# A change to a kernel

A Trainium2 kernel in Tile for eight cores. Each change is traced through the code before it is run; then its result is given, and at the end why.

## The inputs

From the reference program:

~~~python
kernel_name = 'mk_xattn_ffn_d1_seqx_r4_150a1f'
~~~

The reference program's inputs, by name, type and shape, before any split over the cores:

~~~text
x: bfloat16 [16, 256, 512]
ctx_1024: bfloat16 [16, 256, 256]
L0_xattn_Wq: bfloat16 [512, 512]
L0_xattn_bq: bfloat16 [512]
L0_xattn_Wk: bfloat16 [256, 512]
L0_xattn_bk: bfloat16 [512]
L0_xattn_Wv: bfloat16 [256, 512]
L0_xattn_bv: bfloat16 [512]
L0_xattn_Wkv_dca: bfloat16 [256, 1024]
L0_xattn_bkv_dca: bfloat16 [1024]
L0_xattn_qn_w: bfloat16 [32]
L0_xattn_qn_b: bfloat16 [32]
L0_xattn_kn_w: bfloat16 [32]
L0_xattn_kn_b: bfloat16 [32]
L0_xattn_kn_dca_w: bfloat16 [32]
L0_xattn_kn_dca_b: bfloat16 [32]
L0_xattn_Wo: bfloat16 [512, 512]
L0_xattn_bo: bfloat16 [512]
L0_ffn_gate_W: bfloat16 [6, 512]
L0_ffn_W1: bfloat16 [6, 512, 352]
L0_ffn_b1: bfloat16 [6, 352]
L0_ffn_W2: bfloat16 [6, 352, 512]
L0_ffn_b2: bfloat16 [6, 512]
~~~

## The kernel

This version passes the check below. Lines that stand in the diff are not repeated here, as marked.

~~~python
import ml_dtypes
import numpy as np
import concourse.bass as bass
from concourse import mybir
BF = mybir.dt.bfloat16
F32 = mybir.dt.float32
I32 = mybir.dt.int32
U32 = mybir.dt.uint32
ALU = mybir.AluOpType
ACTF = mybir.ActivationFunctionType
AX = mybir.AxisListType
ET = mybir.EngineType
P = 128
KEYS = 240
KT = 120
SCALE = 32 ** -0.5
SAFE = 70.0
def input_shard_spec():
    return {
        "x": (("core_a", "core_b", "hbm"), None, None),
        "ctx_1024": (("core_a", "core_b", "hbm"), None, None),
    }
def _consts():
    p = np.arange(P)
    ident = np.eye(P)
    cen = ident - (p[:, None] // 32 == p[None, :] // 32) / 32.0
    kmask = (p[:, None] // 32 == np.arange(4)[None, :]) * 1.0
    mask8 = (p[:, None] // 16 == np.arange(8)[None, :]) * 1.0
    iota6 = np.tile(np.arange(6.0), (P, 1))
    ind = np.zeros((P, 4, P))
    for c in range(4):
        ind[p, c, 4 * c + p // 32] = 1 / 32.0
# ... lines 33 to 59 stand in the diff
        tc.tile_pool(name="a", bufs=1) as ap,
        tc.tile_pool(name="t", bufs=3) as tp,
        tc.tile_pool(name="ps", bufs=1, space=bass.MemoryType.PSUM) as pp,
    ):
        def psum(tag, shape, dtype=F32):
            return pp.tile(shape, dtype, tag=tag, name=tag, bufs={"mm": 2, "st": 2, "pv": 2}[tag])
        x_sb = ap.tile([P, 4, 512], BF, name="x_sb")
        y_sb = ap.tile([P, 4, 256], BF, name="y_sb")
        xf = ins["x"][:, :, :].flatten_outer_dims().rearrange("(t p) d -> p t d", p=P)
        yf = ins["ctx_1024"][:, :, :].flatten_outer_dims().rearrange("(t p) d -> p t d", p=P)
        csa = wp.tile([P, ca.shape[1]], BF, name="csa")
        csb = wp.tile([P, cb.shape[1]], BF, name="csb")
        wq = wp.tile([P, 4, 512], BF, name="wq")
# ... lines 73 to 158 stand in the diff
        dve.tensor_reduce(out=lo[:], in_=prod[:, :, 0], axis=AX.X, op=ALU.min)
        nlo = sm([1, 2], "nlo")
        dve.tensor_scalar(out=nlo[:], in0=lo[:], scalar1=-1.0, scalar2=None, op0=ALU.mult)
        amax = sm([1, 2], "amax")
        dve.tensor_tensor(out=amax[:], in0=hi[:], in1=nlo[:], op=ALU.max)
        bb = sm([1, 2], "bb")
        dve.tensor_reduce(out=bb[:], in_=prod[:, :, 1], axis=AX.X, op=ALU.add)
        nbb = sm([1, 2], "nbb")
        dve.tensor_scalar(out=nbb[:], in0=bb[:], scalar1=-1.0, scalar2=None, op0=ALU.mult)
        abb = sm([1, 2], "abb")
        dve.tensor_tensor(out=abb[:], in0=bb[:], in1=nbb[:], op=ALU.max)
        t0 = sm([1, 2], "t0")
        dve.tensor_scalar(out=t0[:], in0=amax[:], scalar1=-32.0 * SCALE, scalar2=SAFE, op0=ALU.mult, op1=ALU.add)
        t1 = sm([1, 2], "t1")
        dve.tensor_scalar(out=t1[:], in0=abb[:], scalar1=-SCALE, scalar2=None, op0=ALU.mult)
        t2 = sm([1, 2], "t2")
        dve.tensor_tensor(out=t2[:], in0=t0[:], in1=t1[:], op=ALU.add)
        t3 = sm([1, 2], "t3")
        dve.tensor_scalar(out=t3[:], in0=t2[:], scalar1=0.0, scalar2=None, op0=ALU.max)
        room = sm([1, 2], "room")
        dve.tensor_tensor(out=room[:], in0=t3[:], in1=t3[:], op=ALU.mult)
        sqv = sm([1, 2, 2, 32], "sqv")
        dve.tensor_tensor(out=sqv[:], in0=prod[:, :, 2:4], in1=prod[:, :, 2:4], op=ALU.mult)
        mix = sm([1, 2], "mix")
        dve.tensor_reduce(out=mix[:], in_=sqv[:].rearrange("p g n d -> p g (n d)"), axis=AX.X, op=ALU.add)
        mix2 = sm([1, 2], "mix2")
        dve.tensor_scalar(out=mix2[:], in0=mix[:], scalar1=64.0 * SCALE * SCALE, scalar2=None, op0=ALU.mult)
        safe = sm([1, 2], "safe")
        dve.tensor_tensor(out=safe[:], in0=mix2[:], in1=room[:], op=ALU.is_le)
        both = sm([1, 1], "both")
# ... lines 189 to 295 stand in the diff
                for k in range(2):
                    pe.matmul(vps[:], lhsT=yT[:, k, b * 256 + kt * KT: b * 256 + (kt + 1) * KT],
                              rhs=wkv_h[:, k, :, 1, :], start=k == 0, stop=k == 1)
                act.copy(out=v_sb[:, b, kt, :, 0:32], in_=vps[:].rearrange("p (h d) -> p h d", d=32))
        vd = ap.tile([P, 2, 2, 8, 33], BF, name="vd")
        yrep = ap.tile([P, 2, 2, 8, 16], BF, name="yrep")
        for b in range(2):
            pool.tensor_copy(out=yrep[:, b], in_=yTd[:, :, b, 240:256].unsqueeze(2).to_broadcast([P, 2, 8, 16]))
            vps = psum("mm", [P, 512])
            for k in range(2):
                pe.matmul(vps[:], lhsT=yrep[:, b, k].rearrange("p r k -> p (r k)"), rhs=wd[:, k, 512:1024],
                          start=k == 0, stop=k == 1)
            for half in range(2):
                dve.tensor_tensor(out=vd[:, b, half, :, 0:32],
                                  in0=vps[:, half * 256:(half + 1) * 256].rearrange("p (h d) -> p h d", d=32),
                                  in1=mask8.unsqueeze(2).to_broadcast([P, 8, 32]), op=ALU.mult)
                pool.tensor_copy(out=vd[:, b, half, :, 32], in_=mask8)
        ok = nc.values_load(safe_i[:], engines=[ET.PE, ET.DVE], min_val=0, max_val=1)
        with tc.If(ok < 1):
            for b in range(2):
# ... lines 316 to 326 stand in the diff
                    for c in range(4):
                        pe.matmul(sps[:, 4 * c:4 * c + 4].rearrange("p j k -> p (j k)"),
                                  lhsT=qT[:, c, q0 + qt * 128:q0 + (qt + 1) * 128],
                                  rhs=kdb[:, b, c, 64 * (c % 2):64 * (c % 2) + 64], start=True, stop=True)
                    dm = tp.tile([P, 16], BF, tag="dm", name="dm")
                    dve.tensor_reduce(out=dm[:], in_=sps[:], axis=AX.X, op=ALU.max)
                    dve.tensor_copy(out=mp[:, b, qt, :, 4:8].rearrange("p j c -> p c j"),
                                    in_=dm[:].rearrange("p (c j) -> p c j", c=4))
                tps = psum("mm", [P, 2, 128], BF)
                for qt in range(2):
                    pe.transpose(tps[:, qt], mp[:, b, qt].rearrange("p j c -> p (j c)"), ident)
                dve.tensor_scalar(out=nmT[:, b], in0=tps[:].rearrange("p a b -> p (a b)"), scalar1=-1.0, scalar2=None,
                                  op0=ALU.mult)
        gps = psum("pv", [P, 4, 8], BF)
        for k in range(4):
            pe.transpose(gps[:, k, 0:6], gw[:, k * 128:(k + 1) * 128], ident[0:6, 0:6])
        gwT = wp.tile([P, 4, 6], F32, name="gwT")
        dve.tensor_copy(out=gwT[:], in_=gps[:, :, 0:6])
        bps = psum("pv", [P, 18], BF)
        pe.transpose(bps[:], b1rows[:], ident[0:18, 0:18])
# ... lines 347 to 353 stand in the diff
            for half in range(2):
                for par in range(2):
                    c = 2 * half + par
                    pe.matmul(sd[:, half], lhsT=kdb[:, b, c], rhs=qT[:, c, q0:q0 + 256], start=par == 0, stop=False)
                pe.matmul(sd[:, half], lhsT=seld[:, half], rhs=nmT[:, b], start=False, stop=True)
            act.activation(out=pdT[:], in_=sd[:], func=ACTF.Exp)
            ctx = ap.tile([P, 2, 512], BF, tag="ctx", name="ctx", bufs=2)
            ctd = ap.tile([P, 2, 512], BF, tag="ctd", name="ctd", bufs=2)
            def normalise(ps, dst):
                rd = tp.tile([P, 8], F32, tag="rd", name="rd")
                dve.reciprocal(out=rd[:], in_=ps[:, :, 32])
                dve.tensor_tensor(out=dst.rearrange("p (h d) -> p h d", d=32),
                                  in0=ps[:, :, 0:32], in1=rd[:].unsqueeze(2).to_broadcast([P, 8, 32]), op=ALU.mult)
            for half in range(2):
                for qt in range(2):
                    dps = psum("mm", [P, 8, 33])
# ... lines 370 to 402 stand in the diff
                for qt in range(2):
                    o = cps[:, qt * 128:(qt + 1) * 128]
                    pe.matmul(o, lhsT=ctd[:, qt, c * 128:(c + 1) * 128], rhs=ident, start=True, stop=False)
                    pe.matmul(o, lhsT=ctx[:, qt, c * 128:(c + 1) * 128], rhs=ident, start=False, stop=True)
                dve.tensor_scalar(out=ctxT[:, c], in0=cps[:], scalar1=cvf[:, c:c + 1], scalar2=None, op0=ALU.add)
            x2 = ap.tile([P, 2, 512], BF, tag="x2", name="x2", bufs=2)
            xn2 = ap.tile([P, 2, 512], BF, tag="xn2", name="xn2", bufs=2)
            for qt in range(2):
                ops = psum("mm", [P, 512])
                pe.matmul(ops[:], lhsT=ident, rhs=x_sb[:, 2 * b + qt], start=True, stop=False)
                pe.matmul(ops[:], lhsT=inv128[:], rhs=bo_b[:], start=False, stop=False)
# ... lines 414 to 420 stand in the diff
                    pe.matmul(gps[:, k:k + 1], lhsT=xn2[:, qt, k * 128:(k + 1) * 128], rhs=ones[:, 0:1],
                              start=qt == 0, stop=qt == 1)
            gm = tp.tile([P, 4, 128], F32, tag="gm", name="gm")
            dve.tensor_scalar(out=gm[:], in0=gps[:].unsqueeze(2).to_broadcast([P, 4, 128]), scalar1=1.0 / 256,
                              scalar2=None, op0=ALU.mult)
            lps = psum("pv", [P, 6])
            for k in range(4):
                pe.matmul(lps[:], lhsT=gm[:, k], rhs=gwT[:, k], start=k == 0, stop=k == 3)
            def gt(shape, name, dt=F32):
                return tp.tile(shape, dt, tag=name, name=name, bufs=2)
            lg = gt([P, 8], "lg")
            pool.memset(lg[:, 6:8], -1e30)
            dve.tensor_copy(out=lg[:, 0:6], in_=lps[:])
            top = gt([P, 8], "top")
            dve.max(out=top[:], in_=lg[:])
            idx = gt([P, 8], "idx", U32)
            dve.max_index(out=idx[:], in_max=top[:], in_values=lg[:])
# ... lines 438 to 450 stand in the diff
            dve.tensor_tensor(out=oh[:], in0=iota6.unsqueeze(1).to_broadcast([P, 2, 6]),
                              in1=idf[:].unsqueeze(2).to_broadcast([P, 2, 6]), op=ALU.is_equal)
            bsel = gt([P, 2, 3, 6], "bsel")
            for k2 in range(2):
                dve.tensor_tensor(out=bsel[:, k2], in0=b1c[:], in1=oh[:, k2].unsqueeze(1).to_broadcast([P, 3, 6]),
                                  op=ALU.mult)
            b1s = gt([P, 2, 3], "b1s")
            dve.tensor_reduce(out=b1s[:].rearrange("p k f -> p (k f)"), in_=bsel[:].rearrange("p k f e -> p (k f) e"),
                              axis=AX.X, op=ALU.add)
            gv = gt([P, 6], "gv")
            dve.tensor_scalar(out=gv[:], in0=oh[:, 0], scalar1=g[:, 0:1], scalar2=None, op0=ALU.mult)
            dve.scalar_tensor_tensor(out=gvp[:, b, 0:6], in0=oh[:, 1], scalar=g[:, 1:2], in1=gv[:], op0=ALU.mult,
                                     op1=ALU.add)
            Gp = psum("pv", [P, 128])
            pe.matmul(Gp[:], lhsT=gvp[:, b], rhs=inv128[:], start=True, stop=True)
            G = gt([P, 128], "G", BF)
            dve.tensor_copy(out=G[:], in_=Gp[:])
            xn2T = ap.tile([P, 4, 256], BF, tag="xn2T", name="xn2T", bufs=2)
            tps = psum("mm", [P, 4, 256], BF)
            for k in range(4):
# ... lines 471 to 489 stand in the diff
                pe.matmul(fps[:], lhsT=ident, rhs=x2[:, qt], start=True, stop=False)
                pe.matmul(fps[:], lhsT=G[:], rhs=b2[:], start=False, stop=False)
                for k2 in range(2):
                    for f in range(3):
                        pe.matmul(fps[:], lhsT=hT[:, b, k2, f, qt * 128:(qt + 1) * 128],
                                  rhs=w2f[:, bass.ds(eid[k2] * 1536 + f * 512, 512)],
                                  start=False, stop=k2 == 1 and f == 2)
                act.copy(out=mine[:, qt], in_=fps[:])
            with tc.collective(replica_groups=[list(range(8))], shared_outs=[every[:, b]], sems=1) as cc:
                (recv,) = cc.sems
                cc.remote_dma_broadcast_einops(
                    every[:, b].rearrange("p r t d -> p r (t d)"), mine[:].rearrange("p t d -> p (t d)"),
                    remote_sem=recv, repeat="R p f -> S p R f")
                cc.wait_inc(recv, 16, acquire=[every[:, b]])
            ov = out[:, :, :].rearrange("(r b) (t p) d -> b p r t d", b=2, p=P)
# ... lines 505 to 507 stand in the diff
~~~

## The check

Each version is built for the chip and then run in the instruction-level simulator with its race detector on. The run must end, and the outputs must be finite and agree with the reference within bounds. A version can fail by a data race, a semaphore race, a deadlock, NaN or inf, wrong values, a read of memory that it has not written, or a refusal by the build. The simulator fills memory that was never written with NaN and refuses most reads of bytes that still belong to an earlier tile. Tile gives a tile its slot at its first write; tiles of one tag take their slots in the order in which the code first writes them, while other ready work may be reordered; a deadlock over slots is found when the kernel is built.

## Change 1, to the kernel above

~~~diff
--- before.py
+++ after.py
@@ -33,27 +33,33 @@
     hb = np.zeros((P, 512))
     cc = np.arange(512)
     hb[cc // 32, cc] = 1.0
-    sel = np.zeros((P, 4, KT))
-    for c in range(4):
-        sel[p % 32 == c, c, :] = 1.0
     seld = np.zeros((P, 2, P))
     for half in range(2):
         for par in range(2):
             for j in range(4):
                 seld[32 * j + 4 + 2 * half + par, half, par * 64 + j * 16: par * 64 + j * 16 + 16] = 1.0
-    first = [ident, cen, kmask, mask8, iota6]
-    second = [ind.reshape(P, 512), hb, sel.reshape(P, 480), seld.reshape(P, 256)]
+    perm = np.zeros((2, 2, P, P))
+    for m in range(P):
+        j, d = m // 32, m % 32
+        for two in range(2):
+            perm[two, j // 2, (j % 2) * 64 + two * 32 + d, m] = 1.0
+    rep = (p[:, None] == p[None, :] % 32) * 1.0
+    bcst = [cen, perm[0, 0] @ cen, perm[0, 1] @ cen, perm[1, 0], perm[1, 1], rep]
+    first = [ident, kmask, mask8, iota6] + bcst
+    second = [ind.reshape(P, 512), hb]
+    third = [seld.reshape(P, 256)]
     def cat(parts):
         offs = np.cumsum([0] + [a.shape[1] for a in parts])
         return np.concatenate(parts, 1).astype(ml_dtypes.bfloat16), [int(o) for o in offs]
-    return cat(first), cat(second)
+    return cat(first), cat(second), cat(third)
 def kernel(tc, ins, outs):
     nc = tc.nc
     out = outs[0]
     pe, act, dve, pool, sp = nc.tensor, nc.scalar, nc.vector, nc.gpsimd, nc.sync
-    (ca, oa), (cb, ob) = _consts()
+    (ca, oa), (cb, ob), (cc_, oc) = _consts()
     ctab_a = nc.inline_tensor(ca, name="ctab_a")
     ctab_b = nc.inline_tensor(cb, name="ctab_b")
+    ctab_c = nc.inline_tensor(cc_, name="ctab_c")
     W = {k.split("_", 2)[2]: v for k, v in ins.items() if k.startswith("L0")}
     with (
         tc.tile_pool(name="w", bufs=1) as wp,
@@ -73,86 +79,197 @@
         wkv = wp.tile([P, 2, 1024], BF, name="wkv")
         wd = wp.tile([P, 2, 1024], BF, name="wd")
         wo = wp.tile([P, 4, 512], BF, name="wo")
-        rows = wp.tile([32, P], BF, name="rows")
+        csc = wp.tile([P, cc_.shape[1]], BF, name="csc")
+        rows = wp.tile([26, P], BF, name="rows")
+        dve.memset(rows[:], 0.0)
         sp.dma_start(out=y_sb[:], in_=yf)
         act.dma_start(out=csa[:], in_=ctab_a[:, :])
         sp.dma_start(out=wkv[:, :, 0:512], in_=W["Wk"][:, :].rearrange("(k p) n -> p k n", p=P))
-        act.dma_start(out=wkv[:, :, 512:1024], in_=W["Wv"][:, :].rearrange("(k p) n -> p k n", p=P))
+        NORM = ("kn_w", "kn_b", "qn_w", "qn_b", "kn_dca_w", "kn_dca_b")
+        pool.dma_start(out=rows[0:4], in_=W["bk"][:].rearrange("(c p) -> c p", p=P))
+        pool.dma_start(out=rows[4:8], in_=W["bv"][:].rearrange("(c p) -> c p", p=P))
+        pool.dma_start(out=rows[8:12], in_=W["bq"][:].rearrange("(c p) -> c p", p=P))
+        pool.dma_start(out=rows[12:20], in_=W["bkv_dca"][:].rearrange("(c p) -> c p", p=P))
+        for n, nm in enumerate(NORM):
+            (act if n < 4 else pool).dma_start(out=rows[20 + n:21 + n, 0:32], in_=W[nm][:].unsqueeze(0))
         sp.dma_start(out=x_sb[:], in_=xf)
         act.dma_start(out=wq[:], in_=W["Wq"][:, :].rearrange("(k p) n -> p k n", p=P))
         sp.dma_start(out=csb[:], in_=ctab_b[:, :])
+        act.dma_start(out=wkv[:, :, 512:1024], in_=W["Wv"][:, :].rearrange("(k p) n -> p k n", p=P))
+        sp.dma_start(out=csc[:], in_=ctab_c[:, :])
         act.dma_start(out=wd[:], in_=W["Wkv_dca"][:, :].rearrange("(k p) n -> p k n", p=P))
-        for n, nm in enumerate(("bk", "bv")):
-            for two in range(2):
-                o = 4 + 4 * two + 2 * n
-                pool.dma_start(out=rows[o:o + 2].rearrange("c (j d) -> c j d", j=4),
-                               in_=W[nm][:].rearrange("(c j two d) -> two c j d", c=2, j=4, two=2)[two])
-        NORM = ("kn_w", "kn_b", "qn_w", "qn_b", "kn_dca_w", "kn_dca_b")
-        nrow = wp.tile([1, 6, 32], BF, name="nrow")
-        for n, nm in enumerate(NORM):
-            pool.dma_start(out=rows[20 + n:21 + n].rearrange("p (j d) -> p j d", j=4),
-                           in_=W[nm][:].unsqueeze(0).unsqueeze(0).to_broadcast([1, 4, 32]))
-        pool.dma_start(out=rows[0:4], in_=W["bq"][:].rearrange("(c p) -> c p", p=P))
-        pool.dma_start(out=rows[12:20], in_=W["bkv_dca"][:].rearrange("(c p) -> c p", p=P))
-        for n, nm in enumerate(NORM):
-            sp.dma_start(out=nrow[:, n], in_=W[nm][:].unsqueeze(0))
         sp.dma_start(out=wo[:], in_=W["Wo"][:, :].rearrange("(k p) n -> p k n", p=P))
         w1 = wp.tile([P, 6, 4, 352], BF, name="w1")
         w2 = wp.tile([P, 6, 3, 512], BF, name="w2")
-        pool.memset(w2[96:128, :, 2], 0.0)
+        dve.memset(w2[96:128, :, 2], 0.0)
         b1rows = wp.tile([18, P], BF, name="b1rows")
-        pool.memset(b1rows[:], 0.0)
+        dve.memset(b1rows[:], 0.0)
         b2 = wp.tile([P, 512], BF, name="b2")
-        pool.memset(b2[:], 0.0)
+        dve.memset(b2[:], 0.0)
         gw = wp.tile([6, 512], BF, name="gw")
         bo_b = wp.tile([P, 512], BF, name="bo_b")
-        pool.dma_start(out=gw[:], in_=W["gate_W"][:, :])
+        sp.dma_start(out=gw[:], in_=W["gate_W"][:, :])
         for f in range(3):
             fw = 128 if f < 2 else 96
-            pool.dma_start(out=b1rows[6 * f:6 * f + 6, 0:fw], in_=W["b1"][:, f * 128:f * 128 + fw])
-        pool.dma_start(out=b2[0:6], in_=W["b2"][:, :])
-        pool.dma_start(out=bo_b[:], in_=W["bo"][:].unsqueeze(0).to_broadcast([P, 512]))
-        sp.dma_start(out=w1[:].rearrange("p e k f -> p (e k) f"),
-                     in_=W["W1"][:, :, :].rearrange("e (k p) f -> p (e k) f", p=P))
+            sp.dma_start(out=b1rows[6 * f:6 * f + 6, 0:fw], in_=W["b1"][:, f * 128:f * 128 + fw])
+        sp.dma_start(out=b2[0:6], in_=W["b2"][:, :])
+        sp.dma_start(out=bo_b[:], in_=W["bo"][:].unsqueeze(0).to_broadcast([P, 512]))
+        for h in range(2):
+            sp.dma_start(out=w1[:, 3 * h:3 * h + 3].rearrange("p e k f -> p (e k) f"),
+                         in_=W["W1"][3 * h:3 * h + 3].rearrange("e (k p) f -> p (e k) f", p=P))
         for f in range(3):
             fw = 128 if f < 2 else 96
             sp.dma_start(out=w2[0:fw, :, f], in_=W["W2"][:, f * 128:f * 128 + fw].rearrange("e p n -> p e n"))
-        ident, cen, kmask, mask8, iota6 = (csa[:, oa[i]:oa[i + 1]] for i in range(5))
+        ident, kmask, mask8, iota6, cen, pk0, pk1, pv0, pv1, repm = (csa[:, oa[i]:oa[i + 1]] for i in range(10))
         ind = csb[:, ob[0]:ob[1]].rearrange("p (c m) -> p c m", c=4)
         hb = csb[:, ob[1]:ob[2]]
-        sel = csb[:, ob[2]:ob[3]].rearrange("p (c m) -> p c m", c=4)
-        seld = csb[:, ob[3]:ob[4]].rearrange("p (c m) -> p c m", c=2)
+        seld = csc[:, oc[0]:oc[1]].rearrange("p (c m) -> p c m", c=2)
         act.preload_act_table_set("natural_log_exp_and_others")
-        eps5 = wp.tile([P, 1], F32, name="eps5")
-        pool.memset(eps5[:], 1e-5)
         eps6 = wp.tile([P, 1], F32, name="eps6")
-        pool.memset(eps6[:], 1e-6)
+        dve.memset(eps6[:], 1e-6)
+        mhalf = wp.tile([P, 2], F32, name="mhalf")
+        dve.memset(mhalf[:], -0.5)
         ones = wp.tile([P, 128], BF, name="ones")
-        pool.memset(ones[:], 1.0)
+        dve.memset(ones[:], 1.0)
         inv128 = wp.tile([P, 128], BF, name="inv128")
-        pool.memset(inv128[:], 1.0 / 128)
+        dve.memset(inv128[:], 1.0 / 128)
         kdb = ap.tile([P, 2, 4, 128], BF, name="kdb")
-        pool.memset(kdb[:], 0.0)
+        dve.memset(kdb[:], 0.0)
         mp = ap.tile([P, 2, 2, 4, 32], BF, name="mp")
-        pool.memset(mp[:], 0.0)
+        dve.memset(mp[:], 0.0)
         nmT = ap.tile([P, 2, 256], BF, name="nmT")
-        pool.memset(nmT[:], 0.0)
+        dve.memset(nmT[:], 0.0)
         v_sb = ap.tile([KT, 2, 2, 16, 33], BF, name="v_sb")
-        pool.memset(v_sb[:, :, :, :, 32:33], 1.0)
+        dve.memset(v_sb[:, :, :, :, 32:33], 1.0)
         hT = ap.tile([P, 2, 2, 3, 256], BF, name="hT")
-        pool.memset(hT[96:128, :, :, 2], 0.0)
+        dve.memset(hT[96:128, :, :, 2], 0.0)
         gvp = ap.tile([P, 2, 128], BF, name="gvp")
-        pool.memset(gvp[:], 0.0)
+        dve.memset(gvp[:], 0.0)
         def sm(shape, name, dt=F32):
             return wp.tile(shape, dt, name=name)
+        yT = ap.tile([P, 2, 512], BF, name="yT")
+        for k in range(2):
+            tps = psum("mm", [P, 512], BF)
+            for t in range(4):
+                pe.transpose(tps[:, t * 128:(t + 1) * 128], y_sb[:, t, k * 128:(k + 1) * 128], ident)
+            act.copy(out=yT[:, k], in_=tps[:])
+        yTd = yT[:].rearrange("p k (b s) -> p k b s", b=2)
+        wkv_h = wkv[:].rearrange("p k (h two d) -> p k h two d", two=2, d=32)
+        def centred(name, nk, view):
+            mean = sm([P, nk, 16], name + "m")
+            t = wp.tile([P, nk, 512], BF, name=name)
+            for k in range(nk):
+                dve.tensor_reduce(out=mean[:, k], in_=view(k), axis=AX.X, op=ALU.add)
+            m2 = sm([P, nk, 16], name + "n")
+            dve.tensor_scalar(out=m2[:], in0=mean[:], scalar1=1 / 32.0, scalar2=None, op0=ALU.mult)
+            for k in range(nk):
+                (pool if k % 2 == 0 else dve).tensor_tensor(out=t[:, k].rearrange("p (h d) -> p h d", d=32), in0=view(k),
+                                   in1=m2[:, k].unsqueeze(2).to_broadcast([P, 16, 32]), op=ALU.subtract)
+            return t
+        wkc = centred("wkc", 2, lambda k: wkv_h[:, k, :, 0, :])
+        cps = psum("pv", [P, 26], BF)
+        pe.transpose(cps[:], rows[:], ident[0:26, 0:26])
+        colb = wp.tile([P, 26], BF, name="colb")
+        dve.tensor_copy(out=colb[:], in_=cps[:])
+        kvc = colb[:, 0:8].rearrange("p (c two) -> p two c", two=2)
+        ccp = psum("pv", [P, 26])
+        for par in range(2):
+            pe.matmul(ccp[:, 0:4], lhsT=(pk0, pk1)[par], rhs=kvc[:, par], start=par == 0, stop=par == 1)
+        for par in range(2):
+            pe.matmul(ccp[:, 4:8], lhsT=(pv0, pv1)[par], rhs=kvc[:, par], start=par == 0, stop=par == 1)
+        pe.matmul(ccp[:, 8:16], lhsT=cen, rhs=colb[:, 8:16], start=True, stop=True)
+        pe.matmul(ccp[:, 20:26], lhsT=repm, rhs=colb[:, 20:26], start=True, stop=True)
+        ccen = wp.tile([P, 16], F32, name="ccen")
+        dve.tensor_copy(out=ccen[:], in_=ccp[:, 0:16])
+        ncol = wp.tile([P, 6], F32, name="ncol")
+        dve.tensor_copy(out=ncol[:], in_=ccp[:, 20:26])
+        nq = wp.tile([P, 2], F32, name="nq")
+        dve.tensor_scalar(out=nq[:], in0=ncol[:, 2:4], scalar1=SCALE, scalar2=None, op0=ALU.mult)
+        nkm = wp.tile([P, 2, 4], F32, name="nkm")
+        dve.tensor_tensor(out=nkm[:], in0=ncol[:, 0:2].unsqueeze(2).to_broadcast([P, 2, 4]),
+                          in1=kmask.unsqueeze(1).to_broadcast([P, 2, 4]), op=ALU.mult)
+        cvf = wp.tile([P, 4], F32, name="cvf")
+        dve.tensor_tensor(out=cvf[:], in0=ccen[:, 4:8], in1=colb[:, 16:20], op=ALU.add)
+        def layernorm(srcs, stat_srcs, dsts, eps):
+            n = len(srcs)
+            mv = tp.tile([P, n, 2], F32, tag="bmv", name="bmv")
+            for i, s in enumerate(stat_srcs):
+                st = tp.tile([P, 6], F32, tag="bst", name="bst")
+                dve.bn_stats(out=st[:], in_=s)
+                dve.bn_aggr(out=mv[:, i], in_=st[:])
+            ve = tp.tile([P, n], F32, tag="lnv", name="lnv")
+            dve.tensor_scalar(out=ve[:], in0=mv[:, :, 1], scalar1=eps, scalar2=None, op0=ALU.add)
+            rs = tp.tile([P, n], F32, tag="lnr", name="lnr")
+            pool.tensor_tensor(out=rs[:], in0=ve[:], in1=mhalf[:, 0:n], op=ALU.pow)
+            for i, s in enumerate(srcs):
+                dve.tensor_scalar(out=dsts[i], in0=s, scalar1=mv[:, i, 0:1], scalar2=rs[:, i:i + 1],
+                                  op0=ALU.subtract, op1=ALU.mult)
+        xn = ap.tile([P, 4, 512], BF, name="xn")
+        for t in (0, 2):
+            ss = [x_sb[:, t], x_sb[:, t + 1]]
+            layernorm(ss, ss, [xn[:, t], xn[:, t + 1]], 1e-5)
+        def project(put, ncols, lhsT, nk, rhs, cbias, sfx):
+            ce = [psum("st", [P, 2, 512]) for _ in range(2)]
+            vps = psum("pv", [P, ncols])
+            for c in range(4):
+                t = ce[c // 2][:, c % 2, 0:ncols]
+                for k in range(nk):
+                    pe.matmul(t, lhsT=lhsT[:, k, c * 128:(c + 1) * 128], rhs=rhs(k), start=k == 0, stop=k == nk - 1)
+                sq = tp.tile([P, ncols], BF, tag="sq" + sfx, name="sq")
+                act.activation(out=sq[:], in_=t, func=ACTF.Square, bias=cbias(c))
+                pe.matmul(vps[:], lhsT=ind[:, c], rhs=sq[:], start=c == 0, stop=c == 3)
+            ln = tp.tile([P, ncols], F32, tag="hl" + sfx, name="hl", bufs=2)
+            rs = tp.tile([P, ncols], BF, tag="hr" + sfx, name="hr", bufs=2)
+            act.activation(out=ln[:], in_=vps[:], func=ACTF.Ln, bias=eps6[:])
+            act.activation(out=rs[:], in_=ln[:], func=ACTF.Exp, scale=-0.5)
+            for c in range(4):
+                rps = psum("mm", [P, ncols])
+                pe.matmul(rps[:], lhsT=hb[:, c * 128:(c + 1) * 128], rhs=rs[:], start=True, stop=True)
+                tmp = tp.tile([P, ncols], BF, tag="nt" + sfx, name="nt")
+                dve.scalar_tensor_tensor(out=tmp[:], in0=ce[c // 2][:, c % 2, 0:ncols], scalar=cbias(c),
+                                         in1=rps[:], op0=ALU.add, op1=ALU.mult)
+                put(c, tmp[:])
+        def affine(dst, wcol, bcol):
+            def put(c, t):
+                dve.tensor_scalar(out=dst[:, c], in0=t, scalar1=wcol, scalar2=bcol, op0=ALU.mult, op1=ALU.add)
+            return put
+        kz = ap.tile([P, 16, 512], BF, name="kz")
+        def put_k(c, t):
+            for j in range(4):
+                dve.tensor_scalar(out=kz[:, 4 * c + j], in0=t, scalar1=nkm[:, 0, j:j + 1], scalar2=nkm[:, 1, j:j + 1],
+                                  op0=ALU.mult, op1=ALU.add)
+        project(put_k, 512, wkc, 2, lambda k: yT[:, k], lambda c: ccen[:, c:c + 1], "")
+        wqc = centred("wqc", 4, lambda k: wq[:, k].rearrange("p (h d) -> p h d", d=32))
+        xT = ap.tile([P, 4, 512], BF, name="xT")
+        for k in range(4):
+            tps = psum("mm", [P, 512], BF)
+            for t in range(4):
+                pe.transpose(tps[:, t * 128:(t + 1) * 128], xn[:, t, k * 128:(k + 1) * 128], ident)
+            dve.tensor_copy(out=xT[:, k], in_=tps[:])
+        qT = ap.tile([P, 4, 512], BF, name="qT")
+        project(affine(qT, nq[:, 0:1], nq[:, 1:2]), 512, wqc, 4, lambda k: xT[:, k], lambda c: ccen[:, 8 + c:9 + c], "")
+        wdc = centred("wdc", 2, lambda k: wd[:, k, 0:512].rearrange("p (h d) -> p h d", d=32))
+        kdT = ap.tile([P, 4, 32], BF, name="kdT")
+        project(affine(kdT, ncol[:, 4:5], ncol[:, 5:6]), 32, wdc, 2, lambda k: yTd[:, k, :, 240:256],
+                lambda c: ccen[:, 12 + c:13 + c], "d")
+        for b in range(2):
+            for c in range(4):
+                o = 64 * (c % 2)
+                pool.tensor_tensor(
+                    out=kdb[:, b, c, o:o + 64].rearrange("p (j k) -> p j k", j=4),
+                    in0=kdT[:, c, b * 16:(b + 1) * 16].unsqueeze(1).to_broadcast([P, 4, 16]),
+                    in1=kmask.unsqueeze(2).to_broadcast([P, 4, 16]), op=ALU.mult)
+        pcol = sm([P, 2, 4], "pcol", BF)
+        for i, g in enumerate((0, 4)):
+            dve.tensor_tensor(out=pcol[:, i, 0:2], in0=ncol[:, g:g + 2], in1=ncol[:, 2:4], op=ALU.mult)
+            dve.tensor_tensor(out=pcol[:, i, 2:3], in0=ncol[:, g:g + 1], in1=ncol[:, 3:4], op=ALU.mult)
+            dve.tensor_tensor(out=pcol[:, i, 3:4], in0=ncol[:, g + 1:g + 2], in1=ncol[:, 2:3], op=ALU.mult)
+        pps = psum("pv", [1, 2, 4, 32])
+        for i in range(2):
+            for n in range(4):
+                pe.matmul(pps[:, i, n], lhsT=pcol[:, i, n:n + 1], rhs=ident[:, 0:32], start=True, stop=True)
         prod = sm([1, 2, 4, 32], "prod")
-        kwb = nrow[:].rearrange("p (g two) d -> p g two d", two=2)
-        flags = sm([1, 2], "flags")
-        for i, g in enumerate((0, 2)):
-            wk_, bk_ = nrow[:, 2 * g], nrow[:, 2 * g + 1]
-            wq_, bq_ = nrow[:, 2], nrow[:, 3]
-            for n, (u, v) in enumerate(((wq_, wk_), (bq_, bk_), (wq_, bk_), (wk_, bq_))):
-                dve.tensor_tensor(out=prod[:, i, n], in0=u, in1=v, op=ALU.mult)
+        dve.tensor_copy(out=prod[:], in_=pps[:])
         hi = sm([1, 2], "hi")
         dve.tensor_reduce(out=hi[:], in_=prod[:, :, 0], axis=AX.X, op=ALU.max)
         lo = sm([1, 2], "lo")
@@ -189,107 +306,6 @@
         dve.tensor_tensor(out=both[:], in0=safe[:, 0:1], in1=safe[:, 1:2], op=ALU.mult)
         safe_i = sm([1, 1], "safe_i", I32)
         dve.tensor_copy(out=safe_i[:], in_=both[:])
-        def rstd(var, n, eps, tag):
-            ln = tp.tile([P, n], F32, tag=tag + "l", name=tag + "l")
-            rs = tp.tile([P, n], F32, tag=tag + "r", name=tag + "r")
-            act.activation(out=ln[:], in_=var, func=ACTF.Ln, bias=eps[:])
-            act.activation(out=rs[:], in_=ln[:], func=ACTF.Exp, scale=-0.5)
-            return rs
-        yT = ap.tile([P, 2, 512], BF, name="yT")
-        for k in range(2):
-            tps = psum("mm", [P, 512], BF)
-            for t in range(4):
-                pe.transpose(tps[:, t * 128:(t + 1) * 128], y_sb[:, t, k * 128:(k + 1) * 128], ident)
-            act.copy(out=yT[:, k], in_=tps[:])
-        yTd = yT[:].rearrange("p k (b s) -> p k b s", b=2)
-        wkv_h = wkv[:].rearrange("p k (h two d) -> p k h two d", two=2, d=32)
-        def centred(name, nk, view):
-            mean = sm([P, nk, 16], name + "m")
-            t = wp.tile([P, nk, 512], BF, name=name)
-            for k in range(nk):
-                dve.tensor_reduce(out=mean[:, k], in_=view(k), axis=AX.X, op=ALU.add)
-            m2 = sm([P, nk, 16], name + "n")
-            dve.tensor_scalar(out=m2[:], in0=mean[:], scalar1=1 / 32.0, scalar2=None, op0=ALU.mult)
-            for k in range(nk):
-                pool.tensor_tensor(out=t[:, k].rearrange("p (h d) -> p h d", d=32), in0=view(k),
-                                   in1=m2[:, k].unsqueeze(2).to_broadcast([P, 16, 32]), op=ALU.subtract)
-            return t
-        wkc = centred("wkc", 2, lambda k: wkv_h[:, k, :, 0, :])
-        cps = psum("pv", [P, 26], BF)
-        pe.transpose(cps[:], rows[0:26], ident[0:26, 0:26])
-        colb = wp.tile([P, 26], BF, name="colb")
-        dve.tensor_copy(out=colb[:], in_=cps[:])
-        ccp = psum("pv", [P, 20])
-        pe.matmul(ccp[:], lhsT=cen, rhs=colb[:, 0:20], start=True, stop=True)
-        ccen = wp.tile([P, 20], F32, name="ccen")
-        dve.tensor_copy(out=ccen[:], in_=ccp[:])
-        ncol = wp.tile([P, 6], F32, name="ncol")
-        dve.tensor_copy(out=ncol[:], in_=colb[:, 20:26])
-        nq = wp.tile([P, 2], F32, name="nq")
-        dve.tensor_scalar(out=nq[:], in0=colb[:, 22:24], scalar1=SCALE, scalar2=None, op0=ALU.mult)
-        cvf = wp.tile([P, 4], F32, name="cvf")
-        dve.tensor_tensor(out=cvf[:], in0=colb[:, 8:12], in1=colb[:, 16:20], op=ALU.add)
-        def layernorm(srcs, stat_srcs, dsts, eps):
-            n = len(srcs)
-            mv = tp.tile([P, n, 2], F32, tag="bmv", name="bmv")
-            for i, s in enumerate(stat_srcs):
-                st = tp.tile([P, 6], F32, tag="bst", name="bst")
-                dve.bn_stats(out=st[:], in_=s)
-                dve.bn_aggr(out=mv[:, i], in_=st[:])
-            rs = rstd(mv[:, :, 1], n, eps, "ln")
-            for i, s in enumerate(srcs):
-                dve.tensor_scalar(out=dsts[i], in0=s, scalar1=mv[:, i, 0:1], scalar2=rs[:, i:i + 1],
-                                  op0=ALU.subtract, op1=ALU.mult)
-        xn = ap.tile([P, 4, 512], BF, name="xn")
-        for t in (0, 2):
-            ss = [x_sb[:, t], x_sb[:, t + 1]]
-            layernorm(ss, ss, [xn[:, t], xn[:, t + 1]], eps5)
-        def project(dst, ncols, lhsT, nk, rhs, cbias, wcol, bcol, sfx):
-            ce = [psum("st", [P, 2, 512]) for _ in range(2)]
-            vps = psum("pv", [P, ncols])
-            for c in range(4):
-                t = ce[c // 2][:, c % 2, 0:ncols]
-                for k in range(nk):
-                    pe.matmul(t, lhsT=lhsT[:, k, c * 128:(c + 1) * 128], rhs=rhs(k), start=k == 0, stop=k == nk - 1)
-                sq = tp.tile([P, ncols], BF, tag="sq" + sfx, name="sq")
-                act.activation(out=sq[:], in_=t, func=ACTF.Square, bias=cbias(c))
-                pe.matmul(vps[:], lhsT=ind[:, c], rhs=sq[:], start=c == 0, stop=c == 3)
-            ln = tp.tile([P, ncols], F32, tag="hl" + sfx, name="hl", bufs=2)
-            rs = tp.tile([P, ncols], BF, tag="hr" + sfx, name="hr", bufs=2)
-            act.activation(out=ln[:], in_=vps[:], func=ACTF.Ln, bias=eps6[:])
-            act.activation(out=rs[:], in_=ln[:], func=ACTF.Exp, scale=-0.5)
-            for c in range(4):
-                rps = psum("mm", [P, ncols])
-                pe.matmul(rps[:], lhsT=hb[:, c * 128:(c + 1) * 128], rhs=rs[:], start=True, stop=True)
-                rsb = tp.tile([P, ncols], BF, tag="rb" + sfx, name="rb")
-                act.copy(out=rsb[:], in_=rps[:])
-                tmp = tp.tile([P, ncols], BF, tag="nt" + sfx, name="nt")
-                dve.scalar_tensor_tensor(out=tmp[:], in0=ce[c // 2][:, c % 2, 0:ncols], scalar=cbias(c),
-                                         in1=rsb[:], op0=ALU.add, op1=ALU.mult)
-                dve.tensor_scalar(out=dst[:, c], in0=tmp[:], scalar1=wcol, scalar2=bcol, op0=ALU.mult, op1=ALU.add)
-        kT = ap.tile([P, 4, 512], BF, name="kT")
-        project(kT, 512, wkc, 2, lambda k: yT[:, k], lambda c: ccen[:, 4 + c:5 + c],
-                ncol[:, 0:1], ncol[:, 1:2], "")
-        wqc = centred("wqc", 4, lambda k: wq[:, k].rearrange("p (h d) -> p h d", d=32))
-        xT = ap.tile([P, 4, 512], BF, name="xT")
-        for k in range(4):
-            tps = psum("mm", [P, 512], BF)
-            for t in range(4):
-                pe.transpose(tps[:, t * 128:(t + 1) * 128], xn[:, t, k * 128:(k + 1) * 128], ident)
-            dve.tensor_copy(out=xT[:, k], in_=tps[:])
-        qT = ap.tile([P, 4, 512], BF, name="qT")
-        project(qT, 512, wqc, 4, lambda k: xT[:, k], lambda c: ccen[:, c:c + 1], nq[:, 0:1], nq[:, 1:2], "")
-        wdc = centred("wdc", 2, lambda k: wd[:, k, 0:512].rearrange("p (h d) -> p h d", d=32))
-        kdT = ap.tile([P, 4, 32], BF, name="kdT")
-        project(kdT, 32, wdc, 2, lambda k: yTd[:, k, :, 240:256], lambda c: ccen[:, 12 + c:13 + c],
-                ncol[:, 4:5], ncol[:, 5:6], "d")
-        for b in range(2):
-            for c in range(4):
-                o = 64 * (c % 2)
-                pool.tensor_tensor(
-                    out=kdb[:, b, c, o:o + 64].rearrange("p (j k) -> p j k", j=4),
-                    in0=kdT[:, c, b * 16:(b + 1) * 16].unsqueeze(1).to_broadcast([P, 4, 16]),
-                    in1=kmask.unsqueeze(2).to_broadcast([P, 4, 16]), op=ALU.mult)
         for b in range(2):
             for kt in range(2):
                 vps = psum("mm", [KT, 512])
@@ -316,11 +332,10 @@
                 q0 = b * 256
                 for c in range(4):
                     for j in range(4):
-                        r = slice(32 * j, 32 * j + 32)
                         sps = psum("mm", [P, 2, KEYS])
                         for qt in range(2):
-                            pe.matmul(sps[:, qt], lhsT=qT[r, c, q0 + qt * 128:q0 + (qt + 1) * 128],
-                                      rhs=kT[r, c, q0:q0 + KEYS], start=True, stop=True)
+                            pe.matmul(sps[:, qt], lhsT=qT[:, c, q0 + qt * 128:q0 + (qt + 1) * 128],
+                                      rhs=kz[:, 4 * c + j, q0:q0 + KEYS], start=True, stop=True)
                         dve.tensor_reduce(out=mp[:, b, :, j, c], in_=sps[:], axis=AX.X, op=ALU.max)
                 for qt in range(2):
                     sps = psum("mm", [P, 16, 16])
@@ -347,7 +362,8 @@
         b1c = wp.tile([P, 3, 6], F32, name="b1c")
         dve.tensor_copy(out=b1c[:].rearrange("p f e -> p (f e)"), in_=bps[:])
         every = ap.tile([P, 2, 8, 2, 512], BF, name="every")
-        for b in range(2):
+        S = [{}, {}]
+        def dca_attention(b):
             q0 = b * 256
             pdT = ap.tile([P, 2, 256], BF, tag="pdT", name="pdT", bufs=2)
             sd = psum("mm", [P, 2, 256])
@@ -370,33 +386,36 @@
                     pe.matmul(dps[:].rearrange("p h d -> p (h d)"), lhsT=pdT[:, half, qt * 128:(qt + 1) * 128],
                               rhs=vd[:, b, half].rearrange("p h d -> p (h d)"), start=True, stop=True)
                     normalise(dps, ctd[:, qt, half * 256:(half + 1) * 256])
-            for half in range(2):
-                pv = [psum("pv", [P, 8, 33]) for _ in range(2)]
-                for c in (2 * half, 2 * half + 1):
-                    for jp in range(2):
-                        st = psum("st", [P, 2, 512])
-                        pt = tp.tile([KT, 2, 2, 256], BF, tag="pt", name="pt", bufs=3)
+            S[b].update(ctx=ctx, ctd=ctd, normalise=normalise)
+        def attention(b, c):
+            q0 = b * 256
+            if c % 2 == 0:
+                S[b]["pv"] = [psum("pv", [P, 8, 33]) for _ in range(2)]
+            pv = S[b]["pv"]
+            for jp in range(2):
+                st = psum("st", [P, 2, 512])
+                pt = tp.tile([KT, 2, 2, 256], BF, tag="pt", name="pt", bufs=3)
+                for jj in range(2):
+                    h = 4 * c + 2 * jp + jj
+                    for kt in range(2):
+                        pe.matmul(st[0:KT, jj, kt * 256:(kt + 1) * 256], lhsT=kz[:, h, q0 + kt * KT:q0 + (kt + 1) * KT],
+                                  rhs=qT[:, c, q0:q0 + 256], start=kt == 0, stop=False)
+                    r = 32 * (h % 4) + h // 4
+                    pe.matmul(st[0:KT, jj].rearrange("p (k q) -> p k q", k=2),
+                              lhsT=ident[:, r:r + 1].to_broadcast([P, KT]),
+                              rhs=nmT[:, b].unsqueeze(1).to_broadcast([P, 2, 256]), start=False, stop=True)
+                act.activation(out=pt[:].rearrange("p j k q -> p j (k q)"), in_=st[0:KT], func=ACTF.Exp)
+                for jj in range(2):
+                    h = 4 * c + 2 * jp + jj
+                    for qt in range(2):
                         for kt in range(2):
-                            for jj in range(2):
-                                j = 2 * jp + jj
-                                r = slice(32 * j, 32 * j + 32)
-                                o = st[0:KT, jj, kt * 256:(kt + 1) * 256]
-                                pe.matmul(o, lhsT=kT[r, c, q0 + kt * KT:q0 + (kt + 1) * KT],
-                                          rhs=qT[r, c, q0:q0 + 256], start=True, stop=False)
-                            for jj in range(2):
-                                j = 2 * jp + jj
-                                r = slice(32 * j, 32 * j + 32)
-                                o = st[0:KT, jj, kt * 256:(kt + 1) * 256]
-                                pe.matmul(o, lhsT=sel[r, c], rhs=nmT[r, b], start=False, stop=True)
-                        act.activation(out=pt[:].rearrange("p j k q -> p j (k q)"), in_=st[0:KT], func=ACTF.Exp)
-                        for jj in range(2):
-                            h = 4 * c + 2 * jp + jj
-                            for qt in range(2):
-                                for kt in range(2):
-                                    pe.matmul(pv[qt][:, h % 8], lhsT=pt[:, jj, kt, qt * 128:(qt + 1) * 128],
-                                              rhs=v_sb[:, b, kt, h], start=kt == 0, stop=kt == 1)
-                for qt in range(2):
-                    normalise(pv[qt], ctx[:, qt, half * 256:(half + 1) * 256])
+                            pe.matmul(pv[qt][:, h % 8], lhsT=pt[:, jj, kt, qt * 128:(qt + 1) * 128],
+                                      rhs=v_sb[:, b, kt, h], start=kt == 0, stop=kt == 1)
+            if c % 2 == 1:
+                for qt in range(2):
+                    S[b]["normalise"](pv[qt], S[b]["ctx"][:, qt, (c // 2) * 256:(c // 2 + 1) * 256])
+        def middle(b):
+            ctx, ctd = S[b]["ctx"], S[b]["ctd"]
             ctxT = ap.tile([P, 4, 256], BF, tag="ctxT", name="ctxT", bufs=2)
             for c in range(4):
                 cps = psum("mm", [P, 256])
@@ -414,7 +433,7 @@
                 for c in range(4):
                     pe.matmul(ops[:], lhsT=ctxT[:, c, qt * 128:(qt + 1) * 128], rhs=wo[:, c], start=False, stop=c == 3)
                 act.copy(out=x2[:, qt], in_=ops[:])
-                layernorm([x2[:, qt]], [ops[:]], [xn2[:, qt]], eps5)
+                layernorm([x2[:, qt]], [ops[:]], [xn2[:, qt]], 1e-5)
             gps = psum("pv", [P, 4])
             for k in range(4):
                 for qt in range(2):
@@ -438,13 +457,11 @@
             eid = [pe.value_load(idx[0:1, k:k + 1], min_val=0, max_val=5) for k in range(2)]
             d = gt([P, 1], "d")
             dve.tensor_tensor(out=d[:], in0=top[:, 1:2], in1=top[:, 0:1], op=ALU.subtract)
-            ee = gt([P, 1], "ee")
-            act.activation(out=ee[:], in_=d[:], func=ACTF.Exp)
+            th = gt([P, 1], "th")
+            act.activation(out=th[:], in_=d[:], func=ACTF.Tanh, scale=0.5)
             g = gt([P, 2], "g")
-            es = gt([P, 1], "es")
-            dve.tensor_scalar(out=es[:], in0=ee[:], scalar1=1.0, scalar2=None, op0=ALU.add)
-            dve.reciprocal(out=g[:, 0:1], in_=es[:])
-            dve.tensor_tensor(out=g[:, 1:2], in0=ee[:], in1=g[:, 0:1], op=ALU.mult)
+            dve.tensor_scalar(out=g[:, 1:2], in0=th[:], scalar1=1.0, scalar2=0.5, op0=ALU.add, op1=ALU.mult)
+            dve.tensor_scalar(out=g[:, 0:1], in0=g[:, 1:2], scalar1=-1.0, scalar2=1.0, op0=ALU.mult, op1=ALU.add)
             idf = gt([P, 2], "idf")
             dve.tensor_copy(out=idf[:], in_=idx[:, 0:2])
             oh = gt([P, 2, 6], "oh")
@@ -471,19 +488,25 @@
                 for qt in range(2):
                     pe.transpose(tps[:, k, qt * 128:(qt + 1) * 128], xn2[:, qt, k * 128:(k + 1) * 128], ident)
             act.copy(out=xn2T[:], in_=tps[:])
-            w1f = w1[:].rearrange("p e k f -> p (e k f)")
-            w2f = w2[:].rearrange("p e k f -> p (e k f)")
-            for k2 in range(2):
-                for f in range(3):
-                    fw = 128 if f < 2 else 96
-                    hps = psum("mm", [P, 256])
-                    for k in range(4):
-                        pe.matmul(hps[0:fw], lhsT=w1f[:, bass.ds(eid[k2] * 1408 + (k * 352 + f * 128), fw)],
-                                  rhs=xn2T[:, k], start=k == 0, stop=k == 3)
-                    gl = tp.tile([P, 256], BF, tag="gl", name="gl")
-                    act.activation(out=gl[0:fw], in_=hps[0:fw], func=ACTF.Gelu, bias=b1s[0:fw, k2, f:f + 1])
-                    dve.tensor_scalar(out=hT[0:fw, b, k2, f], in0=gl[0:fw], scalar1=g[0:fw, k2:k2 + 1], scalar2=None,
-                                      op0=ALU.mult)
+            S[b].update(x2=x2, xn2T=xn2T, eid=eid, g=g, G=G, b1s=b1s)
+        w1f = w1[:].rearrange("p e k f -> p (e k f)")
+        w2f = w2[:].rearrange("p e k f -> p (e k f)")
+        def up(b):
+            eid, g, b1s, xn2T = (S[b][n] for n in ("eid", "g", "b1s", "xn2T"))
+            hp = [psum("st", [P, 4, 256]) for _ in range(2)]
+            for i in range(6):
+                k2, f = divmod(i, 3)
+                fw = 128 if f < 2 else 96
+                hps = hp[i // 4][:, i % 4]
+                for k in range(4):
+                    pe.matmul(hps[0:fw], lhsT=w1f[:, bass.ds(eid[k2] * 1408 + (k * 352 + f * 128), fw)],
+                              rhs=xn2T[:, k], start=k == 0, stop=k == 3)
+                gl = tp.tile([P, 256], BF, tag="gl", name="gl")
+                act.activation(out=gl[0:fw], in_=hps[0:fw], func=ACTF.Gelu, bias=b1s[0:fw, k2, f:f + 1])
+                dve.tensor_scalar(out=hT[0:fw, b, k2, f], in0=gl[0:fw], scalar1=g[0:fw, k2:k2 + 1], scalar2=None,
+                                  op0=ALU.mult)
+        def down(b):
+            eid, x2, G = (S[b][n] for n in ("eid", "x2", "G"))
             mine = ap.tile([P, 2, 512], BF, tag="mine", name="mine", bufs=2)
             for qt in range(2):
                 fps = psum("mm", [P, 512])
@@ -505,3 +528,15 @@
             for q in range(2):
                 for t in range(2):
                     (sp if t == 0 else act).dma_start(out=ov[b, :, 4 * q:4 * q + 4, t], in_=every[:, b, 4 * q:4 * q + 4, t])
+        dca_attention(0)
+        for c in range(4):
+            attention(0, c)
+        middle(0)
+        dca_attention(1)
+        for c in range(4):
+            attention(1, c)
+        up(0)
+        down(0)
+        middle(1)
+        up(1)
+        down(1)
~~~

### Trace

1. The hunks in order.
 - `_consts`: drops `sel`, adds `perm`, `rep` and a third table; `csa` holds 10 parts, `csc` holds `seld`.
 - Loads: `rows` [26,128] gets a memset and plain loads; gate, b1, b2, bo move to `sp`; `W1` splits in two; most memsets move from `pool` to `dve`.
 - `mhalf` replaces `eps5`; the layer norm uses `pow` on `pool`.
 - Biases: `ccp` [P,26] from permuting matmuls; new `nkm`, `ncol`.
 - `project` takes `put`, loses `rsb`, and reads `rps` directly; `kz` [P,16,512] replaces `kT`.
 - `prod` comes from `pps` (tag "pv").
 - The If branch and attention use full-height `kz`; the max is added by one broadcast matmul per head.
 - The gate uses Tanh; `up` uses two "st" tiles; the body is split into functions with a new call order.

2. Do the constants unpack correctly? `first` has 4 + 6 = 10 parts and the names are unpacked over `range(10)` in the same order: ident, kmask, mask8, iota6, then cen, pk0, pk1, pv0, pv1, repm. `second` gives offsets 0, 512, 1024 and `third` 0, 256. These agree.

3. Does the bias permutation keep its meaning? The old load took source index c·256 + j·64 + two·32 + d into column 32j+d. In four rows of 128, that index lies in row 2c + j//2 at position (j%2)·64 + two·32 + d, which is exactly the entry of `perm[two, j // 2]`. For m=0: par 0, position 0 for keys and 32 for values. For m=127 (j=3, d=31): par 1, position 95 for keys and 127 for values. `kvc` splits the eight columns as (c two), so columns 0..3 are bk c0, bk c1, bv c0, bv c1. The result matches the four chunks of `wkv_h`. Centering enters through `perm @ cen`.

4. Is every byte of `rows` and `ccp` written before its read? `dve.memset(rows[:], 0.0)` precedes the loads; rows 20..25 get only 32 columns and the rest stay zero. `rep` picks p = m % 32, below 32. In `ccp`, columns 16..19 are never written, but the copies read only 0:16 and 20:26. Each `start=True` group finishes before the next opens, so clearing the bank's bits costs no partial sum.

5. Does the safety value agree? `pcol` holds wk·wq, bk·bq, wk·bq, bk·wq; the old order of the last two was reversed, but `sqv` squares both and sums them. Each `pps` matmul gives `pcol[d]` for d below 32 through `ident[:, 0:32]`. All 256 columns of `pps` are written before the copy.

6. Is the masked key tile right? `nkm[:, 0, j]` is the weight times `kmask` column j and `nkm[:, 1, j]` the bias likewise. For head 4c+j, `kz` is zero outside rows 32j..32j+31, so the K=128 product with `qT[:, c]` leaves only that head. All 16 slots are written at 512 columns by `put_k`.

7. Does the attention accumulation survive? For one `jj`, `st[0:KT, jj]` is one 2 KiB bank. kt=0 has `start=True`, clearing the bits of all four quadrants and writing columns 0..255. kt=1 has start false: columns 256..511 have clear bits, so it overwrites. The third matmul, start false, adds over all 512. The Trainium skill's PSUM page states that overwrite rule and this idiom. Row r = 32·(h%4) + h//4: h=0 gives 0, h=5 gives 33, h=15 gives 99. `nmT` rows follow "(j c)" with c padded to 32, so the row is right.

8. Do the new PSUM tiles fit their slots? `hp` is [P,4,256] in fp32, 4 KiB, the size of [P,2,512]. For i=0..3 it uses tile 0 and for i=4,5 tile 1. Two finished groups share a bank; a Gelu read beside the next matmul in that bank is a same-bank pair that Tile serializes. The "pv" pair is opened at even c and normalised at odd c before `middle` asks for "pv"; `dca_attention` uses "mm". No cycle over slots appears.

9. Do the remaining moved pieces keep their values? With th = tanh(d/2), g1 = (th+1)/2 is the sigmoid of d and g0 = 1 − g1, the same two-way softmax. `S[b]` is filled by `middle(b)` before `up(b)` and `down(b)`. The gate tags have two slots, for b=0 and b=1. `kz` adds 16 KiB while `kT` frees 4; the large tiles stay well below 208 KiB. `pow` on `pool` has SBUF operands only.

10. Is the new `project` operand legal for its engine? The old lines copied first: `act.copy(out=rsb[:], in_=rps[:])`, then `in1=rsb[:]`. The new line is `in0=ce[c // 2][:, c % 2, 0:ncols]`, `in1=rps[:]`. `ce` comes from `psum("st", ...)` and `rps` from `psum("mm", ...)`. Both are tensor inputs of one `dve.scalar_tensor_tensor`; `cbias(c)` is an SBUF pointer scalar and is not counted. The Trainium skill's PSUM page states that a VectorE instruction may take at most one tensor input from PSUM, and that the chip otherwise reads the second as zeros and reports no error.

11. How far does it reach? The line runs for c=0..3 in each of the three `project` calls: 12 instructions, unconditional, first met at keys c=0. No line copies `rps` into SBUF. If the build let it through and zeros were read, `tmp` would be 0 and `kz`, `qT` and `kdT` would collapse to their bias columns: finite and wrong. The operand pair is visible at build time, as both tiles have a static memory space.

12. The rest of the diff closes, including the bank bits and the reordered calls. The one finding is the pair of PSUM inputs, present on every schedule. It breaks an operand rule, so a build refusal is the likeliest first report; wrong values come next, should the builder not test the pair. A pass remains possible only if neither the builder nor the simulator applies the rule.

Verdict before the run: the build refuses it (chance of passing: 22 in 100).

### Result

The version was refused by the build.

~~~text
AssertionError: scalar_tensor_tensor: in0 and in1 cannot both be in PSUM; an instruction reads at most one non-scalar input from PSUM (copy one to SBUF first)
~~~

## Trying a fix

Steps 10 and 11 found it: in `project`, `in0` is the "st" tile `ce` and `in1` the "mm" tile `rps`, the two PSUM inputs that the message names for `scalar_tensor_tensor`. A repair must put one into SBUF; `rps` can first be copied into `tmp`, without another tile.

~~~diff
--- before.py
+++ after.py
@@ -227,6 +227,7 @@
                 pe.matmul(rps[:], lhsT=hb[:, c * 128:(c + 1) * 128], rhs=rs[:], start=True, stop=True)
                 tmp = tp.tile([P, ncols], BF, tag="nt" + sfx, name="nt")
+                act.copy(out=tmp[:], in_=rps[:])
                 dve.scalar_tensor_tensor(out=tmp[:], in0=ce[c // 2][:, c % 2, 0:ncols], scalar=cbias(c),
-                                         in1=rps[:], op0=ALU.add, op1=ALU.mult)
+                                         in1=tmp[:], op0=ALU.add, op1=ALU.mult)
                 put(c, tmp[:])
         def affine(dst, wcol, bcol):
~~~

Each of the 12 instructions now has one PSUM tensor input. Input and output are the same elements of `tmp`, so the overlap is harmless, and the bf16 rounding is that of the old `rsb`. No tile is added. The main risk is space: `kz` takes 12 KiB more than `kT`, and a count of the printed tiles comes to about 215 KiB against roughly 208 KiB usable. The refusal came before any such total was tested. Chance of passing: 46 in 100.

The patched version was refused by the build.

~~~text
ValueError: Not enough space for pool "t" with 28.3125 kb per partition, max_allocated=0 in MemoryType.SB. There was 21.53125 kb per partition left
Pool allocated at kernel.py:67
~~~

### A second try, on top of the first

The PSUM operand fault is gone: the build now reaches the pool sizes, which that assertion had hidden. Pool "t" needs 28.3125 kb and 21.53125 are left, so 6.78125 are missing. The change set this off: `kz` holds 16 * 512 bf16, 16 KiB, where `kT` held 4. Step 9 counted only that pair against a free margin. `kz` is the change's aim, so the space must come from tiles that need not exist together. `wkc`, `wqc` and `wdc` hold 2, 4 and 2 KiB, each with its own slot, though each is last read by its own `project`, before the next is made. One tag takes 4 KiB, saving 4 in "w". `gm` keeps three 2 KiB slots for two uses, one per `middle`; one slot saves 4 in "t". Together 8 KiB cover the lack.

~~~diff
--- before.py
+++ after.py
@@ -158,5 +158,5 @@
         def centred(name, nk, view):
             mean = sm([P, nk, 16], name + "m")
-            t = wp.tile([P, nk, 512], BF, name=name)
+            t = wp.tile([P, nk, 512], BF, tag="wc", name=name)
             for k in range(nk):
                 dve.tensor_reduce(out=mean[:, k], in_=view(k), axis=AX.X, op=ALU.add)
@@ -441,5 +441,5 @@
                     pe.matmul(gps[:, k:k + 1], lhsT=xn2[:, qt, k * 128:(k + 1) * 128], rhs=ones[:, 0:1],
                               start=qt == 0, stop=qt == 1)
-            gm = tp.tile([P, 4, 128], F32, tag="gm", name="gm")
+            gm = tp.tile([P, 4, 128], F32, tag="gm", name="gm", bufs=1)
             dve.tensor_scalar(out=gm[:], in0=gps[:].unsqueeze(2).to_broadcast([P, 4, 128]), scalar1=1.0 / 256,
                               scalar2=None, op0=ALU.mult)
~~~

Pool "t" falls to 24.3125 kb and the space left rises to 25.53125, a margin of 1.21875. Each new slot wait points back in code order: `wqc` waits for the key matmuls, `wdc` for the query ones, the second `gm` for the first `lps` group. No cycle follows from that. PSUM keeps eight banks: two for "mm", four for "st", two for "pv". What remains is a fault that only the run would show, such as in the gate or the `pow`. Chance of passing: 74 in 100.

The patched version passed the check.

The pass confirms the single PSUM input and the 8 KiB saved; neither pool saving was tested alone, and the patched version was not run on a chip. For the check it cures both faults. It gives up the dropped copy, now `act.copy` into `tmp`, and some overlap: `wqc` and `wdc` wait for the previous projection's matmuls, the second `gm` for the first's. The layout of `kz` and the new call order stay.

## Why change 1 failed

A VectorE instruction may take at most one tensor input from PSUM, as the Trainium skill's PSUM page states; a pointer scalar does not count. In the passing kernel `act.copy(out=rsb[:], in_=rps[:])` kept the product within that limit.

The second fault is one of space. Without `offset=`, each tag of a pool reserves `bufs` slots of its largest tile for as long as the pool is open, here the whole kernel, whether or not the tiles live together, and the sum over the open pools must fit the partition. Before the change the 4 KiB `kT` left room for that sum.

On a chip. The build refuses this version, so no program exists and nothing reaches a chip.

The trace in hindsight. The forecast was right. Step 10 decided it by tracing `ce` and `rps` to their PSUM tags and noting the removed copy. The result settles the doubt of steps 11 and 12: the builder does test the operand pair.

Step 9 is false at "the large tiles stay well below 208 KiB". The first try's result shows pool "t" 6.78125 kb short with the operand fault gone, and that patch had added no tile. The step compared `kz` with `kT` and never summed the pools; `every` alone takes 32 KiB. So "The rest of the diff closes" and "The one finding" in step 12 are false too: the space fault was there behind the first refusal.

Step 1 errs in calling `ncol` new: the passing kernel already had that tile, copied from `colb[:, 20:26]`, and the change only fills it from `ccp`.

To carry over. When a change drops a PSUM-to-SBUF copy to save an instruction, list the memory space of each tensor input of the VectorE instruction that read the copy; at most one may be in PSUM, pointer scalars aside. When it also enlarges a tile, sum every tag's slots over all open pools, since an earlier refusal can hide the overflow.
